# A change to a kernel

A Trainium2 kernel in raw Bass. Each change is traced through the code before it is run; then its result is given, and at the end why.

## The inputs

From the reference program:

~~~python
kernel_name = 'mk_conv_preact_d2_conv_nhwc512_r2_d96499'
~~~

The reference program's inputs, by name, type and shape:

~~~text
x: float32 [8, 48, 48, 256]
L0_conv_W_in: float32 [256, 1024]
L0_conv_conv_k: float32 [3, 3, 1, 512]
L0_conv_W_xproj: float32 [512, 40]
L0_conv_W_dt: float32 [8, 512]
L0_conv_b_dt: float32 [512]
L0_conv_A_log: float32 [16]
L0_conv_Dskip: float32 [512]
L0_conv_W_dtN: float32 [512, 16]
L0_conv_b_dtN: float32 [16]
L0_conv_ln_g: float32 [512]
L0_conv_ln_b: float32 [512]
L0_conv_W_out: float32 [512, 256]
L0_conv_b_out: float32 [256]
L1_conv_W: float32 [256, 256]
L1_conv_b: float32 [256]
~~~

## The kernel

This version passes the check below. Parts that the changes do not touch are left out, as marked.

~~~python
import itertools
from contextlib import ExitStack
import concourse.bass as bass
from concourse import mybir
F32 = mybir.dt.float32
BF16 = mybir.dt.bfloat16
ALU = mybir.AluOpType
ACT = mybir.ActivationFunctionType
B, H, W, C = 8, 48, 48, 256
D, NS, RANK = 512, 16, 8
GROUP = 8
P = 128
CH, DC = C // P, D // P
ROWS = 8
T = ROWS * W
K = H // ROWS
NT = T // P
HW = H * W
HALO = (ROWS + 2) * W
WP = W + 2
TAPS = 3
LN_EPS = GN_EPS = 1e-5
C_ROW = NS
DT_ROW = 2 * NS
XP_ROWS = DT_ROW + RANK
NWORK = 2
NHT = NT
PIECE = 4
NPIECE = NS // PIECE
BSLOTS = 3
NCOPY = 12
PRE, PRE2, POST, L1, TIN, GN1 = "pre", "pre2", "post", "l1", "tin", "gn1"
L1_SLOTS = {1: ((0, 9),), 2: ((1, 1), (2, 9)), 3: ((3, 1), (4, 9)), 4: ((5, 1),)}
L1_AT = {kc: k for k, taken in L1_SLOTS.items() for kc, _ in taken}
BOTH_AT = 9
TO_STEP = {1: 4, 9: 13}
TIN_CHUNKS = {2: (0, 1), 3: (2, 3), 4: (4, 5)}
TIN_STEPS = (0, 6)
Q = 32
NQ = P // Q
STEPS = TAPS
NBT = T * DC // 512
Y_LAG = 1
NTD = NT - 1
OWN = (10, 11,)
NWT = NS - len(OWN)
CUT = 1024
FAR = 1e30
LEAST = 1e-28
STEP_GROUPS = {
    0: ([("main", "yi2")], [(PRE, "xh2")], []),
    1: ([], [(PRE, "xh3")], []),
    2: ([], [(PRE, "cv0")], []),
    3: ([], [(PRE, "cv1")], []),
    4: ([(POST, "bt0")], [(PRE, "cv2")], []),
    5: ([(POST, "bt1")], [(PRE, "cv3")], []),
    6: ([(POST, "bt2")], [(PRE, "xp")], []),
    7: ([(PRE, "ct")], [(PRE, "dt0"), (PRE, "dt1")], []),
    8: ([], [(PRE, "dt2"), (PRE, "dt3")], []),
    10: ([], [(POST, "z0"), (POST, "z1")], []),
    11: ([], [(POST, "z2"), (POST, "z3")], []),
    12: ([], [], [(PRE, "dn")]),
    13: ([], [(PRE2, "xh0"), (POST, "wo0")], []),
    14: ([(PRE, "yi0")], [(PRE2, "xh1")], []),
    15: ([(PRE, "yi1")], [(POST, "wo1")], []),
}
def l1_step(a, h):
    return a if a == BOTH_AT else a + h
def groups(k, s):
    early, late, dve = (list(x) for x in STEP_GROUPS.get(s, ((), (), ())))
    for kc, a in L1_SLOTS.get(k, ()):
        dve += [(L1, f"l{kc}_{h}") for h in range(CH) if s == l1_step(a, h)]
        if s == TO_STEP[a]:
            early += [(L1, f"to{kc}_0"), (L1, f"to{kc}_1")]
    if k in TIN_CHUNKS and s in TIN_STEPS:
        kc = TIN_CHUNKS[k][TIN_STEPS.index(s)]
        early += [(TIN, f"ti{kc}_0"), (TIN, f"ti{kc}_1")]
    if k == 1:
        dve += {1: [(GN1, "gm1")], 2: [(GN1, "gv1")], 4: [(GN1, "b1")]}.get(s, [])
    if k == 4:
        dve += {10: [(TIN, "gm0")], 11: [(TIN, "gv0")]}.get(s, [])
    return early, dve, late
def does(b, k):
    if not isinstance(b, int):
        return {"main", PRE, PRE2, POST, L1, TIN, GN1}
    kinds = set()
    if 0 <= b < B:
        kinds.add("main")
    if 0 <= b * K + k + 1 < B * K:
        kinds.add(PRE)
    if 0 <= b * K + k + 2 < B * K:
        kinds.add(PRE2)
    if 0 <= b * K + k - 1 < B * K:
        kinds.add(POST)
    if 1 <= b <= B:
        kinds.add(GN1)
    if 1 <= b < B:
        kinds.add(L1)
    if -1 <= b < B - 1:
        kinds.add(TIN)
    return kinds
def is_first(b):
    return isinstance(b, int) and b == -1
def following(b, k):
    return (b, k + 1) if k < K - 1 else (b + 1, 0)
def preceding(b, k):
    return (b, k - 1) if k > 0 else (b - 1, K - 1)
def bank_turns():
    turns, fills = {}, [0] * NWORK
    for b in range(-1, B + 1):
        n = 0
        for k in range(K):
            for s in range(NS):
                for kind, name in itertools.chain(*groups(k, s)):
# ... lines 115 to 119 left out
                    n += 1
    return turns
TURNS = bank_turns()
def turn(b, k, name):
    back = 0
    while k < 0:
        k, back = k + K, back + 1
    if isinstance(b, int):
        return TURNS.get((b - back, k, name))
    known = {i: TURNS[i - back, k, name] for i in range(1, B - 1) if (i - back, k, name) in TURNS}
    bank, last = known[B - 2]
    growth = last - known[B - 3][1]
    assert all(known[i] == (bank, last - (B - 2 - i) * growth) for i in known)
    assert last - (B - 3) * growth >= 0
    return bank, b * growth + (last - (B - 2) * growth)
def vssm_lif_kernel(nc, x, w_in, conv_k, w_xproj, w_dt, b_dt, a_log, dskip, w_dtn, b_dtn, ln_g, ln_b,
                    w_out, b_out, w1, b1, out):
    ctx = ExitStack()
    with ctx:
        def sb(name, shape, dt=F32):
            return ctx.enter_context(nc.sbuf_tensor(name, shape, dt))
        def sem(name):
            return ctx.enter_context(nc.semaphore(name))
        ident = sb("ident", [P, P])
        group_mean = sb("group_mean", [P, P])
        win = sb("win", [P, CH, 2 * D])
# ... lines 146 to 164 left out
        b1s = sb("b1s", [P, CH])
        fire_at = sb("fire_at", [P, CH])
        b1cs = sb("b1cs", [P, CH])
        units = sb("units", [P, 2])
        half_neg = sb("half_neg", [P, 4])
        far = sb("far", [P, DC])
        img = sb("img", [P, 2, CH, HW])
        volt = sb("volt", [P, CH, HW])
        xin = sb("xin", [P, NT, C])
        xn = sb("xn", [P, 3, CH, HALO])
# ... lines 175 to 208 left out
        decay = ctx.enter_context(nc.psum_tensor("decay", [P, DC, T], F32))
        ht = ctx.enter_context(nc.psum_tensor("ht", [P, NHT, 512], F32))
        work = ctx.enter_context(nc.psum_tensor("work", [P, NWORK, 512], F32))
        brow = nc.dram_tensor("brow", [NS, T], F32).ap()
        rows_v = nc.dram_tensor("rows_of_xh", [DC, P, (H + 2) * WP], F32).ap()
# ... lines 214 to 231 left out
        s_a0 = sem("first_decay_ready")
        s_dec = [sem(f"decay_part{h}_ready") for h in range(2)]
        s_ux = sem("scan_input_without_carry")
        s_u = sem("scan_input_ready")
        s_scan0 = sem("first_scan_parts_done")
        s_scan = sem("scans_done")
        s_far = sem("first_column_set")
        s_ht = sem("states_transposed")
        s_y = sem("y_accumulated_by_dve")
        s_wt = sem("last_tile_weighed")
        s_y2 = sem("last_tile_accumulated")
        s_carry = sem("carry_saved")
        s_cs = sem("carry_decayed")
        s_lnsum = sem("ln_sums_by_dve")
        s_lnact = sem("ln_sums_by_act")
        s_lnp = sem("ln_by_pool")
        s_yn = sem("y_normed")
        s_yz = sem("y_gated")
        s_w1s = sem("w1_scaled")
        s_unit = sem("membrane_unit_doubled")
        s_kept = sem("membrane_copied")
        s_b1s = sem("l1_bias_ready")
        s_spike = sem("spikes_added")
        s_end_l = sem("last_image_l1_filled")
        s_end_f = sem("last_image_fired")
        s_end_t = sem("last_image_turned")
        s_end_o = sem("last_image_evicted")
        s_out = sem("out_tile_stored")
        s_edge = sem("xn_edge_zeroed")
        s_hold = {e: sem(f"{e}_wait_held") for e in ("pool", "act", "dve", "sp", "pe")}
        block = ctx.enter_context(nc.Block())
        def need(eng, s, value):
            if not isinstance(value, int) or value > 0:
                eng.wait_ge(s, value)
        def hold(name, eng, b):
            if not isinstance(b, int):
                eng.sem_inc(s_hold[name], 1)
        def await_filled(eng, b, k, name):
            at = turn(b, k, name)
            if at is not None:
                eng.wait_ge(filled[at[0]], at[1] + 1)
                return at[0]
        def await_emptied(eng, b, k, name):
            at = turn(b, k, name)
            if at is not None:
                eng.wait_ge(emptied[at[0]], at[1] + 1)
        def claim(pe, b, k, name):
            i, before = turn(b, k, name)
            need(pe, emptied[i], before)
            return i
        def piece_slot(k, p):
            return (NPIECE * k + p) % BSLOTS
        def piece_turn(b, k, p):
            return b * (NPIECE * K // BSLOTS) + (NPIECE * k + p) // BSLOTS
        def flat(v):
            return v.rearrange("p c t -> p (c t)")
        def weighings(q, n):
            return q * NWT + sum(m not in OWN for m in range(n))
        def img_par(b, d=0):
            return (b + d + 2) % 2
        def walk(eng, iteration):
            for k in range(2, K):
                iteration(-1, k)
            for b in range(B):
                for k in range(K):
                    iteration(b, k)
            for k in range(2):
                iteration(B, k)
        def first_x(kc):
            return st[:, :, :, :].rearrange("p j c t -> p (j c t)")[:, kc * NT * C:(kc + 1) * NT * C].rearrange(
                "p (m c) -> p m c", c=C)
        def end_spikes(kc, h):
            return xb[:, 2 * (kc % 2) + h, :]
        def end_tile(kc):
            if kc == K - 2:
                return ot[:, :, :]
            if kc == K - 1:
                return xin[:, :, :]
            return y[:, :, :, :].rearrange("p a m d -> p (a m d)")[:, kc * NT * C:(kc + 1) * NT * C].rearrange(
                "p (m c) -> p m c", c=C)
        x_v = x.rearrange("b (k r) w c -> b k (r w) c", r=ROWS)
        out_v = out.rearrange("b (k r) w c -> b k (r w) c", r=ROWS)
        @block.sync
        def _(sp):
            def load(dst, src):
                sp.dma_start(dst, src, allow_slow_non_contiguous=True).then_inc(s_w, 16)
            def load_x(b, kc, d):
                before = {0: 4 - K, 1: 2, 2: 2, 3: 3, 4: 3, 5: 4}[kc]
                await_filled(sp, b, before, f"ti{(kc - 1) % K}_1")
                sp.dma_start(xin[:, :, :], x_v[b + d, kc].rearrange("(m p) c -> p m c", p=P)).then_inc(s_xin, 16)
# ... lines 322 to 341 left out
            def store(b, kc):
                await_emptied(sp, b, L1_AT[kc], f"to{kc}_1")
                sp.dma_start(out_v[b - 1, kc].rearrange("(m p) c -> p m c", p=P),
                             ot[:, :, :]).then_inc(s_out, 16)
            def put_rows(b, k, c):
                qc = b * K + k + 1
                await_emptied(sp, b, k, f"xh{c}")
                need(sp, s_tri[c], qc * STEPS * 16)
                hold("sp", sp, b)
                kq = (k + 1) % K
                r0 = 0 if kq == 0 else TAPS - 1
                sp.dma_start(rows_v[c][:, (kq * ROWS + r0) * WP:((kq + 1) * ROWS + 2) * WP],
                             xhp[:, c % 3, r0:, :].rearrange("p r w -> p (r w)")).then_inc(s_put[c], 16)
            def get_rows(b, k, c):
                qc = b * K + k + 1
                await_filled(sp, b, k if c > 1 else k - 1, f"cv{(c - 2) % DC}")
                sp.wait_ge(s_put[c], (qc + 1) * 16)
                hold("sp", sp, b)
                top = (k + 1) % K * ROWS
                for dy in range(TAPS):
                    sp.dma_start(tri[dy * Q:(dy + 1) * Q, c % 2, :, :, :].rearrange("i g r w -> i g (r w)"),
                                 rows_v[c].rearrange("(g i) e -> i g e", i=Q)[:, :, (top + dy) * WP:(top + dy + ROWS) * WP]
                                 ).then_inc(s_tri[c], 16)
            def write_rows(b, k):
                q1 = b * K + k + 1
                await_emptied(sp, b, k, "dn")
                if "main" in does(b, k):
                    sp.wait_ge(s_bbc[piece_slot(k, NPIECE - 1)], 16 * (piece_turn(b, k, NPIECE - 1) + 1))
                hold("sp", sp, b)
                sp.dma_start(brow, xp[0:NS, :]).then_inc(s_brow, 16)
                sp.wait_ge(s_brow, 16 * (q1 + 1))
                hold("sp", sp, b)
            def load_piece(b, k, p):
                g = (b * K + k) * NPIECE + p
                need(sp, s_u, PIECE * (g + 1 - BSLOTS))
                hold("sp", sp, b)
                rows = brow[p * PIECE:(p + 1) * PIECE, :].rearrange("(o n) t -> o (n t)", o=1)
                i = piece_slot(k, p)
                sp.dma_start(bbc[:, i, :, :].rearrange("p n t -> p (n t)"),
                             rows.to_broadcast([P, PIECE * T])).then_inc(s_bbc[i], 16)
            def iteration(b, k):
                do = does(b, k)
                l1 = L1_SLOTS.get(k, ()) if L1 in do else ()
                if PRE in do:
                    put_rows(b, k, 2)
                    put_rows(b, k, 3)
                    get_rows(b, k, 2)
                if "main" in do:
                    load_piece(b, k, NPIECE - 1)
                if PRE in do:
                    get_rows(b, k, 3)
                for kc, a in l1:
                    if a == 1:
                        store(b, kc)
                if TIN in do and not is_first(b) and k in TIN_CHUNKS:
                    load_x(b, TIN_CHUNKS[k][1], 1)
                    if TIN_CHUNKS[k][1] < K - 1:
                        load_x(b, TIN_CHUNKS[k][1] + 1, 1)
                if k == 1 and TIN in do:
                    load_x(b, 0, 1)
                if PRE in do:
                    write_rows(b, k)
                    load_piece(*following(b, k), 0)
                    load_piece(*following(b, k), 1)
                for kc, a in l1:
                    if a == 9:
                        store(b, kc)
                if PRE2 in do:
                    put_rows(*following(b, k), 0)
                    put_rows(*following(b, k), 1)
                    get_rows(*following(b, k), 0)
                    get_rows(*following(b, k), 1)
                if PRE in do:
                    load_piece(*following(b, k), 2)
            walk(sp, iteration)
            for kc in range(K):
                sp.wait_ge(s_end_o, 2 * kc + 2)
                sp.dma_start(out_v[B - 1, kc].rearrange("(m p) c -> p m c", p=P), end_tile(kc)).then_inc(s_out, 16)
            sp.wait_ge(s_out, B * K * 16 + 16)
        N_W = (1 + TAPS * TAPS + 4 + 1 + 6 + 1 + 2) * 16
        @block.gpsimd
        def _(pool):
            g = nc.gpsimd
            g.memset(wdt[:, :], 0.0)
            g.memset(half_neg[:, :], -0.5)
            g.memset(far[:, :], FAR)
            g.memset(eps[:, :], LN_EPS)
            g.memset(units[:, 0:1], 0.5)
            g.memset(units[:, 1:2], 1.0)
            g.memset(ident[:, :], 0.0)
            g.memset(group_mean[:, :], 1.0 / GROUP).then_inc(s_set_pool, 1)
            pool.wait_ge(s_set_pool, 1)
            g.affine_select(out=ident[:, :], in_=ident[:, :], compare_op=ALU.not_equal, fill=1.0, base=0,
                            pattern=[[-1, P]], channel_multiplier=1)
            gm = group_mean[:, :].rearrange("p (g e) -> p g e", e=GROUP)
# ... lines 437 to 443 left out
            g.memset(xhp[:, :, :, :], 0.0).then_inc(s_set_pool, 1)
            g.memset(volt[:, :, :], 0.0).then_inc(s_set_pool, 1)
            def build_weights():
                pool.wait_ge(s_w, N_W)
                pool.wait_ge(s_set_pool, 3)
                for c in range(DC):
                    g.tensor_scalar(skip_diag[:, c, :], ident[:, :], skip[:, c:c + 1], None, ALU.mult)
                pool.wait_ge(s_set_dve, 1)
                g.tensor_tensor(conv_w[:, :, :, :].rearrange("p g t j -> p (g t) j"),
                                unit[:, :].unsqueeze(1).to_broadcast([TAPS * Q, DC * NQ * TAPS, Q]),
                                taps[:, :, :].rearrange("p g t -> p (g t)").unsqueeze(2)
                                .to_broadcast([TAPS * Q, DC * NQ * TAPS, Q]), ALU.mult).then_inc(s_set_pool, 1)
            def scale_input(w, e, b, k):
                await_emptied(pool, b, k, f"gv{w}")
                g.tensor_tensor(gn_rs[w][:, :], gn_ve[w][:, :], half_neg[:, 0:CH], ALU.pow).then_inc(s_gpl[w], 1)
                pool.wait_ge(s_gpl[w], e * 3 + 1)
                g.tensor_tensor(gn_mr[w][:, :], gn_mu[w][:, :], gn_rs[w][:, :], ALU.mult).then_inc(s_gpl[w], 1)
                pool.wait_ge(s_gpl[w], e * 3 + 2)
                hold("pool", pool, b)
                g.tensor_scalar(gn_nb[w][:, :], gn_mr[w][:, :], -1.0, 0.0, ALU.mult, ALU.add).then_inc(s_gpl[w], 1)
            def zero_edges(b, k):
                k1 = (k + 1) % K
                if k1 in (0, K - 1):
                    await_filled(pool, b, k - 1, f"z{DC - 1}")
                    hold("pool", pool, b)
                    edge = slice(0, W) if k1 == 0 else slice(HALO - W, HALO)
                    g.memset(xn[:, k1 % 3, :, edge], 0.0).then_inc(s_edge, 1)
            def scan_input(b, k, n, ahead):
# ... lines 472 to 488 left out
                if kq > 0:
                    u.then_inc(s_ux, 1)
                    pool.wait_ge(s_ux, (bq * (K - 1) + kq - 1) * NS + n + 1)
                    pool.wait_ge(s_cs, (bq * (K - 1) + kq - 1) * 2 + (1 if n < NCOPY else 2))
                    g.tensor_tensor(st[:, j, :, 0], st[:, j, :, 0], cs[:, :, n], ALU.add).then_inc(s_u, 1)
                else:
                    u.then_inc(s_u, 1)
            def decay_carry(b, k, e, lo, hi):
                pool.wait_ge(s_a0, e + 1)
                pool.wait_ge(s_carry, e * NS + hi)
                if lo == 0:
                    pool.wait_ge(s_u, (b * K + k) * NS + NCOPY)
                elif k > 1:
                    pool.wait_ge(s_u, (b * K + k) * NS)
                hold("pool", pool, b)
                g.tensor_tensor(cs[:, :, lo:hi], carry[:, :, lo:hi], a0[:, :, lo:hi], ALU.mult).then_inc(s_cs, 1)
            def accumulate_last(b, k, n, before):
                kq = (k - before) % K
                i = (b * K + k - before) * NS + n
                if n in OWN:
                    return
                if n == 0:
                    await_emptied(pool, b, k, "yi2")
                else:
                    pool.wait_ge(s_y2, i)
                pool.wait_ge(s_wt, weighings(b * K + k - before, n + 1))
                g.tensor_tensor(y[:, kq % 2, NTD, :], y[:, kq % 2, NTD, :], weighed[:, n % 2, :],
                                ALU.add).then_inc(s_y2, 1)
            def gate(b, k, c):
                p0 = (k - 1) % 2
                yg = y[:, p0, :, :].rearrange("p m d -> p (m d)").rearrange("p (c t) -> p c t", c=DC)
                await_emptied(pool, b, k, f"z{c}")
                await_emptied(pool, b, k, f"bt{((c + 1) * T - 1) // 512}")
                g.tensor_tensor(zs[:, c, :], zs[:, c, :], yg[:, c, :], ALU.mult).then_inc(s_yz, 1)
            def iteration(b, k):
                do = does(b, k)
                q0 = b * K + k - 1
                if is_first(b) and k == K - 1:
                    build_weights()
                for s in range(NS):
                    if s == 12 and k == 4 and TIN in do:
                        scale_input(0, b + 1, b, k)
                    if "main" in do:
# ... lines 532 to 535 left out
                    if s < NS - 1 and "main" in do:
                        scan_input(b, k, s + 1, 0)
                    if s == NS - 1 and PRE in do:
                        scan_input(b, k, 0, 1)
                    if s >= Y_LAG and "main" in do:
# ... lines 541 to 570 left out
        def _(act):
            a = nc.scalar
            TABLES = "natural_log_exp_and_others"
            a.preload_act_table_set(TABLES)
            def iteration(b, k):
# ... lines 576 to 578 left out
                p0, p1 = (k - 1) % 2, k1 % 2
                main, pre, post = "main" in do, PRE in do, POST in do
                def bank_copy(name, dst, cols, rows=P, view=lambda v: v, func=ACT.Copy, **kw):
                    i = await_filled(act, b, k, name)
                    if name[:2] == "ti":
                        hold("act", act, b)
                    a.activation(dst, view(work[0:rows, i, 0:cols]), func, **kw).then_inc(emptied[i], 1)
                def next_decay(s):
                    n = (s + 1) % NS
# ... lines 588 to 599 left out
                def clear_first_column():
                    await_emptied(act, b, k, f"dt{DC - 1}")
                    await_filled(act, b, k, "dn")
                    if k < K - 1:
                        act.wait_ge(s_a0, b * (K - 1) + k + 1)
                    a.activation(dt[:, p1, :, 0], far[:, :], ACT.Copy).then_inc(s_far, 1)
                def save_carry(n):
                    e = b * (K - 1) + k
                    act.wait_ge(s_scan, (b * K + k) * NS + n + 1)
                    need(act, s_cs, (e - 1) * 2 + (1 if n < NCOPY else 2))
                    hold("act", act, b)
                    a.activation(carry[:, :, n], st[:, (k * NS + n) % 3, :, T - 1], ACT.Copy).then_inc(s_carry, 1)
                def weigh(n, before):
                    kq = (k - before) % K
                    i = (b * K + k - before) * NS + n
                    if n == 0:
                        await_emptied(act, b, k - 1, "ct")
                    if n in OWN:
                        return
                    need(act, s_y2, i - 1)
                    act.wait_ge(s_ht, NT * (i + 1))
                    a.activation(weighed[:, n % 2, :], ht[:, NTD, :], ACT.Copy,
                                 scale=ct[:, kq % 2, NTD * NS + n:NTD * NS + n + 1]).then_inc(s_wt, 1)
                def first_decay():
                    e = b * (K - 1) + k
                    await_emptied(act, b, k, f"dt{DC - 1}")
                    need(act, s_cs, e * 2)
                    hold("act", act, b)
                    if isinstance(b, int) and b <= 0:
                        act.wait_ge(s_set_dve, 3)
                    for c in range(DC):
                        last = a.activation(a0[:, c, :], neg_a[:, :], ACT.Exp, scale=dt[:, p1, c, 0:1])
                    last.then_inc(s_a0, 1)
# ... lines 633 to 695 left out
                def copy_membrane(kc, h):
                    act.wait_ge(s_spike, ((b - 1) * K + kc) * CH + h + 1)
                    hold("act", act, b)
                    i = turn(b, k, f"l{kc}_{h}")[0]
                    a.activation(volt[:, h, kc * T:(kc + 1) * T], work[:, i, 0:T], ACT.Identity,
                                 bias=b1s[:, h:h + 1]).then_inc(s_kept, 1)
                def normalise_input():
                    bx, kx = following(*following(b, k))
                    act.wait_ge(s_gpl[0], bx * 3 + 3)
                    await_filled(act, b, k, f"z{DC - 1}")
                    hold("act", act, b)
                    lo = kx * T - W
                    r0, r1 = W, (HALO - W if kx == K - 1 else HALO)
                    for h in range(CH):
                        last = a.activation(xn[:, kx % 3, h, r0:r1],
                                            img[:, img_par(b, 0 if k < K - 2 else 1), h, lo + r0:lo + r1],
                                            ACT.Identity, bias=gn_nb[0][:, h:h + 1], scale=gn_rs[0][:, h:h + 1])
                    last.then_inc(s_xn, 1)
                if is_first(b) and k == K - 1:
                    act.wait_ge(s_w, N_W)
                    a.activation(neg_a[:, :], a_raw[:, :], ACT.Exp).then_inc(s_set_act, 1)
                for s in range(NS):
# ... lines 718 to 763 left out
                    if main and k < K - 1:
                        save_carry(s)
                    for kc, a0_step in (L1_SLOTS.get(k, ()) if L1 in do else ()):
                        for h in range(CH):
                            if s == l1_step(a0_step, h):
# ... lines 769 to 784 left out
        def _(dve):
            v = nc.vector
            dve.wait_ge(s_set_pool, 3)
            for dy in range(TAPS):
                last = v.tensor_copy(unit[dy * Q:(dy + 1) * Q, :], ident[dy * Q:(dy + 1) * Q, dy * Q:(dy + 1) * Q])
            last.then_inc(s_set_dve, 1)
            def build_weights():
                dve.wait_ge(s_w, N_W)
                dve.wait_ge(s_setp, 1)
                v.tensor_copy(w1t[:, :, :].rearrange("p h n -> p (h n)"), ht[:, 0, :]).then_inc(s_set_dve, 1)
                dve.wait_ge(s_set_act, 1)
                dve.wait_ge(s_set_dve, 2)
                v.tensor_scalar(neg_a[:, :], neg_a[:, :], -1.0, -LEAST, ALU.mult, ALU.min).then_inc(s_set_dve, 1)
            def channel_means(w, e):
                dve.wait_ge(s_gst[w], (e + 1) * CH * K)
                hold("dve", dve, e)
                for h in range(CH):
                    v.bn_aggr(gn_mv[w][:, h, :], gn_st[w][:, h, :]).then_inc(s_gag[w], 1)
            def group_deviation(w, e, b, k):
                i = await_filled(dve, b, k, f"gm{w}")
                mean, off, square = (work[:, i, j * CH:(j + 1) * CH] for j in range(3))
                v.tensor_copy(gn_mu[w][:, :], mean)
                v.tensor_tensor(gn_dm[w][:, :], gn_mv[w][:, :, 0], mean, ALU.subtract).then_inc(s_gdv[w], 1)
                v.tensor_tensor(off, gn_mv[w][:, :, 0], mean, ALU.subtract).then_inc(s_gdv[w], 1)
                dve.wait_ge(s_gdv[w], e * 4 + 2)
                v.tensor_tensor(square, off, gn_dm[w][:, :], ALU.mult).then_inc(s_gdv[w], 1)
                dve.wait_ge(s_gdv[w], e * 4 + 3)
                v.tensor_tensor(gn_dv[w][:, :], square, gn_mv[w][:, :, 1], ALU.add).then_inc(s_gdv[w], 1)
                dve.wait_ge(s_gdv[w], e * 4 + 4)
                dve.sem_inc(emptied[i], 1)
            def group_variance(w, b, k):
                i = await_filled(dve, b, k, f"gv{w}")
                v.tensor_scalar(gn_ve[w][:, :], work[:, i, 0:CH], GN_EPS, None, ALU.add).then_inc(emptied[i], 1)
            def fire(b, k, kc, h):
                cols = slice(kc * T, (kc + 1) * T)
                if h == 0:
                    if kc == 0:
                        dve.wait_ge(s_b1s, b)
                    await_filled(dve, b, L1_AT[kc - 1] if kc > 0 else L1_AT[K - 1] - K, f"to{(kc - 1) % K}_1")
                i = await_filled(dve, b, k, f"l{kc}_{h}")
                now = work[:, i, 0:T]
                v.scalar_tensor_tensor(out=ob[:, h, :], in0=now, scalar=fire_at[:, h:h + 1],
                                       in1=img[:, img_par(b, -1), h, cols], op0=ALU.is_ge,
                                       op1=ALU.add).then_inc(s_spike, 1)
            def result_stats(b, k, h):
                kc = (k - 1) % K
                await_emptied(dve, b, k, f"wo{h}")
                hold("dve", dve, b)
                v.bn_stats(gn_st[1][:, h, kc * 6:kc * 6 + 6],
                           img[:, img_par(b, -1 if k == 0 else 0), h, kc * T:(kc + 1) * T]).then_inc(s_gst[1], 1)
            def reset(b, k, kc, h):
                cols = slice(kc * T, (kc + 1) * T)
                dve.wait_ge(s_kept, ((b - 1) * K + kc) * CH + h + 1)
                hold("dve", dve, b)
                i = turn(b, k, f"l{kc}_{h}")[0]
                now = work[:, i, 0:T]
                v.scalar_tensor_tensor(out=volt[:, h, cols], in0=now, scalar=fire_at[:, h:h + 1], in1=volt[:, h, cols],
                                       op0=ALU.is_lt, op1=ALU.mult).then_inc(emptied[i], 1)
            def accumulate(b, k, n, before, m):
                kq = (k - before) % K
                q = b * K + k - before
                i = q * NS + n
                dve.wait_ge(s_ht, 3 * i + m + 1)
                if n == 0:
                    if m == 0:
                        await_emptied(dve, b, k - 1, "ct")
                        hold("dve", dve, b)
                    await_emptied(dve, b, k - 1, f"yi{m}")
                else:
                    dve.wait_ge(s_y, NTD * (i - 1) + m + 1)
                total = None
                if n == NS - 1:
                    need(dve, s_lnact, q * 5 - 3)
                    total = ln_sum[:, m:m + 1]
                v.scalar_tensor_tensor(out=y[:, kq % 2, m, :], in0=ht[:, m, :],
                                       scalar=ct[:, kq % 2, m * NS + n:m * NS + n + 1],
                                       in1=y[:, kq % 2, m, :], op0=ALU.mult, op1=ALU.add,
                                       accum_out=total).then_inc(s_y, 1)
            def accumulate_last(b, k, n):
                i = (b * K + k) * NS + n
                dve.wait_ge(s_ht, NT * (i + 1))
                dve.wait_ge(s_y2, i)
                v.scalar_tensor_tensor(out=y[:, k % 2, NTD, :], in0=ht[:, NTD, :],
                                       scalar=ct[:, k % 2, NTD * NS + n:NTD * NS + n + 1],
                                       in1=y[:, k % 2, NTD, :], op0=ALU.mult, op1=ALU.add).then_inc(s_y2, 1)
            def scan(b, k, n, h):
                i = (b * K + k) * NS + n
                lo, hi = ((0, CUT), (CUT, DC * T))[h]
                state = flat(st[:, (k * NS + n) % 3, :, :])
                dve.wait_ge(s_dec[h], i + 1)
                if h == 0:
                    dve.wait_ge(s_u, i + 1)
                else:
                    dve.wait_ge(s_scan0, i + 1)
                v.tensor_tensor_scan(state[:, lo:hi], flat(decay[:, :, :])[:, lo:hi], state[:, lo:hi],
                                     0.0 if h == 0 else state[:, lo - 1:lo], ALU.mult,
                                     ALU.add).then_inc((s_scan0, s_scan)[h], 1)
            def iteration(b, k):
                do = does(b, k)
                q0, q1 = b * K + k - 1, b * K + k + 1
                k1 = (k + 1) % K
                p0, p1 = (k - 1) % 2, k1 % 2
                main, pre, post = "main" in do, PRE in do, POST in do
                if is_first(b) and k == K - 1:
                    build_weights()
                for s in range(NS):
                    for h in range(2):
                        if main:
                            scan(b, k, s, h)
                        if h == 1 and L1 in do:
                            for kc, a in L1_SLOTS.get(k, ()):
                                if a == BOTH_AT and s == a + 1:
                                    reset(b, k, kc, 1)
                                if a == BOTH_AT and s == a:
                                    fire(b, k, kc, 0)
                                if a != BOTH_AT and s in (a, a + 1):
                                    fire(b, k, kc, s - a)
                        if s >= Y_LAG and main:
                            accumulate(b, k, s - Y_LAG, 0, h)
                        if s < Y_LAG and post:
                            accumulate(b, k, NS - Y_LAG + s, 1, h)
                    if main and s >= Y_LAG and s - Y_LAG in OWN:
                        accumulate_last(b, k, s - Y_LAG)
                    if s == 12 and pre:
                        jw = await_filled(dve, b, k, "dn")
                        v.scalar_tensor_tensor(out=xp[0:NS, :], in0=work[0:NS, jw, 0:T], scalar=bn_rows[:, 0:1],
                                               in1=xp[0:NS, :], op0=ALU.add, op1=ALU.mult).then_inc(emptied[jw], 1)
                    if s == 14 and post:
                        result_stats(b, k, 0)
                    if s == 0 and POST in does(*preceding(b, k)):
                        result_stats(*preceding(b, k), 1)
                    if L1 in do:
                        for kc, a in L1_SLOTS.get(k, ()):
                            if a == BOTH_AT and s == a:
                                reset(b, k, kc, 0)
                                fire(b, k, kc, 1)
                            if a != BOTH_AT and s in (a, a + 1):
                                reset(b, k, kc, s - a)
                    if TIN in do and k in TIN_CHUNKS and s - 1 in TIN_STEPS:
                        kc = TIN_CHUNKS[k][TIN_STEPS.index(s - 1)]
                        for h in range(CH):
                            await_emptied(dve, b, k, f"ti{kc}_{h}")
                            hold("dve", dve, b)
                            v.bn_stats(gn_st[0][:, h, kc * 6:kc * 6 + 6],
                                       img[:, img_par(b, 1), h, kc * T:(kc + 1) * T]).then_inc(s_gst[0], 1)
                    if k == 4 and TIN in do:
                        if s == 9:
                            channel_means(0, b + 1)
                        if s == 10:
                            group_deviation(0, b + 1, b, k)
                        if s == 11:
                            group_variance(0, b, k)
                    if k == 1 and GN1 in do:
                        if s == 0:
                            channel_means(1, b - 1)
                        if s == 1:
                            group_deviation(1, b - 1, b, k)
                        if s == 2:
                            group_variance(1, b, k)
                        if s == 4:
                            jw = await_filled(dve, b, k, "b1")
                            dve.wait_ge(s_w1s, b)
                            v.scalar_tensor_tensor(out=b1s[:, :], in0=work[:, jw, 0:CH], scalar=units[:, 0:1],
                                                   in1=b1cs[:, :], op0=ALU.mult, op1=ALU.add).then_inc(emptied[jw], 1)
                            await_emptied(dve, b, 1, "b1")
                            v.tensor_scalar(fire_at[:, :], b1s[:, :], -1.0, units[:, 1:2], ALU.mult,
                                            ALU.add).then_inc(s_b1s, 1)
            walk(dve, iteration)
            dve.wait_ge(s_b1s, B)
            for j in range(K * CH):
                kc, h = divmod(j, CH)
                cols = slice(kc * T, (kc + 1) * T)
                dve.wait_ge(s_end_l, j + 1)
                need(dve, s_end_t, 2 * (kc - 1))
                v.scalar_tensor_tensor(out=end_spikes(kc, h), in0=ht[:, j % NHT, 0:T], scalar=fire_at[:, h:h + 1],
                                       in1=img[:, img_par(B, -1), h, cols], op0=ALU.is_ge,
                                       op1=ALU.add).then_inc(s_end_f, 1)
        @block.tensor
        def _(pe):
            t = nc.tensor
            pe.wait_ge(s_set_pool, 3)
            def turn_w1():
                pe.wait_ge(s_w1, 16)
                for hi in range(CH):
                    for ho in range(CH):
                        last = t.transpose(ht[:, 0, hi * C + ho * P:hi * C + (ho + 1) * P],
                                           w1s[:, ho, hi * P:(hi + 1) * P], ident[:, :])
                last.then_inc(s_setp, 1)
            def conv(b, k, c, i):
                pe.wait_ge(s_tri[c], (b * K + k + 2) * STEPS * 16)
                hold("pe", pe, b)
                if is_first(b):
                    pe.wait_ge(s_set_dve, 2)
                    pe.wait_ge(s_set_pool, 6)
                for dx in range(TAPS):
                    for g in range(NQ):
                        last = t.matmul(work[g * Q:(g + 1) * Q, i, 0:T].rearrange("p (r w) -> p r w", w=W),
                                        conv_w[:, c * NQ + g, dx, :], tri[:, c % 2, g, :, dx:dx + W],
                                        start=dx == 0, stop=dx == TAPS - 1)
                return last
            def iteration(b, k):
                do = does(b, k)
                q0, q1 = b * K + k - 1, b * K + k + 1
                k1 = (k + 1) % K
                p0, p1 = (k - 1) % 2, k1 % 2
                main, pre = "main" in do, PRE in do
                xn0, xn1 = (k - 1) % 3, k1 % 3
                def transposes(n, before):
# ... lines 993 to 995 left out
                    for m in range(NT):
# ... lines 997 to 1004 left out
                        for c in range(DC):
                            last = t.transpose(ht[:, m, c * P:(c + 1) * P],
                                               st[:, j, c, m * P:(m + 1) * P], ident[:, :])
                        last.then_inc(s_ht, 1)
                if is_first(b) and k == K - 1:
                    turn_w1()
                for s in range(NS):
                    early, dve, late = groups(k, s)
                    for kind, name in early + [("states", "")] + dve + late:
                        if kind == "states":
# ... lines 1015 to 1018 left out
                            continue
                        if kind not in do:
                            continue
                        bc, kc = following(b, k) if kind == PRE2 else (b, k)
# ... lines 1023 to 1025 left out
                        elif name[:2] == "xh":
                            c = int(name[2:])
                            if is_first(b) and c == 0 and k < K - 1:
                                pe.wait_ge(s_w, N_W)
                                pe.wait_ge(s_set_pool, 4)
# ... lines 1031 to 1049 left out
                        elif name == "ct":
                            await_emptied(pe, b, k, "xp")
                            hold("pe", pe, b)
                            for m in range(NT):
                                last = t.transpose(work[:, i, m * XP_ROWS:(m + 1) * XP_ROWS], xp[:, m * P:(m + 1) * P],
                                                   ident[0:XP_ROWS, 0:XP_ROWS])
                        elif name[:2] == "dt":
                            c = int(name[2:])
                            await_emptied(pe, b, k, "xp")
                            last = t.matmul(work[:, i, 0:T], wdt[:, c * P:(c + 1) * P], xp[:, :], start=True, stop=True)
                        elif name == "dn":
                            await_emptied(pe, b, k, f"dt{DC - 1}")
# ... lines 1062 to 1065 left out
                        elif name[:2] == "bt":
                            pe.wait_ge(s_yn, q0 * NT + NT)
                            yn = xb[:, :, :].rearrange("p c t -> p (c t)").rearrange("p (m d) -> p m d", m=NT)
                            for o in range(4):
                                c, m = divmod(int(name[2:]) * 4 + o, NT)
                                last = t.transpose(work[:, i, o * P:(o + 1) * P], yn[:, m, c * P:(c + 1) * P],
                                                   ident[:, :])
                        elif name[:2] == "wo":
                            h = int(name[2:])
                            t.matmul(work[:, i, 0:T], ident[:, :],
                                     img[:, img_par(b, -1 if k == 0 else 0), h, (k - 1) % K * T:((k - 1) % K + 1) * T],
                                     start=True, stop=False)
                            for c in range(DC):
                                pe.wait_ge(s_yz, q0 * DC + c + 1)
                                last = t.matmul(work[:, i, 0:T], wo[:, c, h * P:(h + 1) * P], zs[:, c, :],
                                                start=False, stop=c == DC - 1)
                        elif name[:2] == "yi":
                            m = int(name[2:])
                            par = k % 2 if m == 2 else p1
                            for c in range(DC):
                                last = t.matmul(work[:, i, c * P:(c + 1) * P], xc[:, par, c, m * P:(m + 1) * P],
                                                skip_diag[:, c, :], start=True, stop=True)
                        elif name[:2] == "ti":
                            kc, h = int(name[2]), int(name[4])
                            tile = first_x(kc) if is_first(b) else xin[:, :, :]
                            pe.wait_ge(s_xin, K * 16 if is_first(b) else ((b + 1) * K + kc + 1) * 16)
                            for m in range(NT):
                                last = t.transpose(work[:, i, m * P:(m + 1) * P], tile[:, m, h * P:(h + 1) * P],
                                                   ident[:, :])
                        elif name[0] == "l":
                            kc, h = int(name[1]), int(name[3])
# ... lines 1097 to 1099 left out
                            else:
                                await_emptied(pe, b - 1, k, name)
                            t.matmul(work[:, i, 0:T], ident[:, :], volt[:, h, kc * T:(kc + 1) * T],
                                     start=True, stop=False)
                            for hi in range(CH):
                                last = t.matmul(work[:, i, 0:T], w1s[:, hi, h * P:(h + 1) * P],
                                                img[:, img_par(b, -1), hi, kc * T:(kc + 1) * T],
                                                start=False, stop=hi == CH - 1)
                        elif name[:2] == "to":
                            kc, half = int(name[2]), int(name[4])
                            pe.wait_ge(s_spike, ((b - 1) * K + kc + 1) * CH)
                            for m in ((0, 1) if half == 0 else (2,)):
                                for h in range(CH):
                                    o = (m - 2 * half) * C + h * P
                                    last = t.transpose(work[:, i, o:o + P], ob[:, h, m * P:(m + 1) * P],
                                                       ident[:, :])
                        elif name == "b1":
                            pe.wait_ge(s_gpl[1], (b - 1) * 3 + 3)
                            for ho in range(CH):
                                for hi in range(CH):
                                    last = t.matmul(work[:, i, ho:ho + 1], w1t[:, hi, ho * P:(ho + 1) * P],
                                                    gn_nb[1][:, hi:hi + 1], start=hi == 0, stop=hi == CH - 1)
                        elif name[:2] == "gm":
                            w = int(name[2])
                            e = b + 1 if w == 0 else b - 1
                            pe.wait_ge(s_gag[w], e * CH + CH)
                            last = t.matmul(work[:, i, 0:CH], group_mean[:, :], gn_mv[w][:, :, 0], start=True, stop=True)
                        elif name[:2] == "gv":
                            w = int(name[2])
                            e = b + 1 if w == 0 else b - 1
                            pe.wait_ge(s_gdv[w], e * 4 + 4)
                            last = t.matmul(work[:, i, 0:CH], group_mean[:, :], gn_dv[w][:, :], start=True, stop=True)
                        last.then_inc(filled[i], 1)
            walk(pe, iteration)
            def end_l1(j):
                kc, h = divmod(j, CH)
                need(pe, s_end_f, j - NHT + 1)
                t.matmul(ht[:, j % NHT, 0:T], ident[:, :], volt[:, h, kc * T:(kc + 1) * T], start=True, stop=False)
                for hi in range(CH):
                    last = t.matmul(ht[:, j % NHT, 0:T], w1s[:, hi, h * P:(h + 1) * P],
                                    img[:, img_par(B, -1), hi, kc * T:(kc + 1) * T],
                                    start=False, stop=hi == CH - 1)
                last.then_inc(s_end_l, 1)
            def end_turn(kc):
                pe.wait_ge(s_end_f, CH * (kc + 1))
                for half, tiles in enumerate(((0, 1), (2,))):
                    need(pe, s_end_o, 2 * (kc - 1) + half + 1)
                    for m in tiles:
                        for h in range(CH):
                            o = (m - 2 * half) * C + h * P
                            last = t.transpose(work[:, half, o:o + P], end_spikes(kc, h)[:, m * P:(m + 1) * P],
                                               ident[:, :])
                    last.then_inc(s_end_t, 1)
            pe.wait_ge(s_w1s, B)
            pe.wait_ge(s_y, B * K * NS * NTD)
            pe.wait_ge(s_wt, B * K * NWT)
            for i in range(NWORK):
                pe.wait_ge(emptied[i], 1 + max(n for bank, n in TURNS.values() if bank == i))
            for kc in range(K):
                end_l1(CH * kc)
                end_l1(CH * kc + 1)
                if kc > 0:
                    end_turn(kc - 1)
            end_turn(K - 1)
_INS = ['x', 'L0_conv_W_in', 'L0_conv_conv_k', 'L0_conv_W_xproj', 'L0_conv_W_dt', 'L0_conv_b_dt', 'L0_conv_A_log',
        'L0_conv_Dskip', 'L0_conv_W_dtN', 'L0_conv_b_dtN', 'L0_conv_ln_g', 'L0_conv_ln_b', 'L0_conv_W_out',
        'L0_conv_b_out', 'L1_conv_W', 'L1_conv_b']
_OUTS = [((B, H, W, C), 'float32')]
def kernel(**inputs):
# ... lines 1169 to 1171 left out
    from concourse.bass_utils import run_bass_kernel_spmd as _run
    nc = _bacc.Bacc("TRN2", target_bir_lowering=False, num_devices=1)
    arrays, args = {}, []
    for name in _INS:
        a = _np.ascontiguousarray(inputs[name])
        arrays[f"in_{name}_dram"] = a
        args.append(nc.dram_tensor(f"in_{name}_dram", a.shape, _mybir.dt.from_np(a.dtype), kind="ExternalInput").ap())
    for i, (shape, dtype) in enumerate(_OUTS):
        dt = _mybir.dt.from_np(_np.dtype(dtype))
        args.append(nc.dram_tensor(f"out_{i}_dram", shape, dt, kind="ExternalOutput").ap())
    vssm_lif_kernel(nc, *args)
    r = _run(nc, [arrays], core_ids=[0])
    got = tuple(r.results[0][f"out_{i}_dram"] for i in range(len(_OUTS)))
    return got[0]
~~~

## The check

Each version is built for the chip and then run in the instruction-level simulator with its race detector on. The run must end, and the outputs must be finite and agree with the reference within bounds. A version can fail by a data race, a semaphore race, a deadlock, NaN or inf, wrong values, a read of memory that it has not written, or a refusal by the build. The simulator fills memory that was never written with NaN and refuses most reads of bytes that still belong to an earlier tile.

## Change 1, to the kernel above

~~~diff
--- before.py
+++ after.py
@@ -30,12 +30,11 @@
 BSLOTS = 3
 NCOPY = 12
 PRE, PRE2, POST, L1, TIN, GN1 = "pre", "pre2", "post", "l1", "tin", "gn1"
-L1_SLOTS = {1: ((0, 9),), 2: ((1, 1), (2, 9)), 3: ((3, 1), (4, 9)), 4: ((5, 1),)}
+L1_SLOTS = {1: ((0, 5),), 2: ((1, 1), (2, 5)), 3: ((3, 1), (4, 5)), 4: ((5, 1),)}
 L1_AT = {kc: k for k, taken in L1_SLOTS.items() for kc, _ in taken}
-BOTH_AT = 9
-TO_STEP = {1: 4, 9: 13}
+TO_STEP = {1: 4, 5: 13}
 TIN_CHUNKS = {2: (0, 1), 3: (2, 3), 4: (4, 5)}
-TIN_STEPS = (0, 6)
+TIN_STEPS = (0, 3)
 Q = 32
 NQ = P // Q
 STEPS = TAPS
@@ -65,7 +64,7 @@
     15: ([(PRE, "yi1")], [(POST, "wo1")], []),
 }
 def l1_step(a, h):
-    return a if a == BOTH_AT else a + h
+    return a + h
 def groups(k, s):
     early, late, dve = (list(x) for x in STEP_GROUPS.get(s, ((), (), ())))
     for kc, a in L1_SLOTS.get(k, ()):
@@ -253,6 +252,7 @@
         s_b1s = sem("l1_bias_ready")
         s_spike = sem("spikes_added")
         s_end_l = sem("last_image_l1_filled")
+        s_end_v = sem("last_image_charged")
         s_end_f = sem("last_image_fired")
         s_end_t = sem("last_image_turned")
         s_end_o = sem("last_image_evicted")
@@ -385,6 +385,9 @@
                 if PRE in do:
                     put_rows(b, k, 2)
                     put_rows(b, k, 3)
+                if TIN in do and not is_first(b) and k in TIN_CHUNKS:
+                    load_x(b, TIN_CHUNKS[k][1], 1)
+                if PRE in do:
                     get_rows(b, k, 2)
                 if "main" in do:
                     load_piece(b, k, NPIECE - 1)
@@ -393,10 +396,8 @@
                 for kc, a in l1:
                     if a == 1:
                         store(b, kc)
-                if TIN in do and not is_first(b) and k in TIN_CHUNKS:
-                    load_x(b, TIN_CHUNKS[k][1], 1)
-                    if TIN_CHUNKS[k][1] < K - 1:
-                        load_x(b, TIN_CHUNKS[k][1] + 1, 1)
+                if TIN in do and not is_first(b) and k in TIN_CHUNKS and TIN_CHUNKS[k][1] < K - 1:
+                    load_x(b, TIN_CHUNKS[k][1] + 1, 1)
                 if k == 1 and TIN in do:
                     load_x(b, 0, 1)
                 if PRE in do:
@@ -404,7 +405,7 @@
                     load_piece(*following(b, k), 0)
                     load_piece(*following(b, k), 1)
                 for kc, a in l1:
-                    if a == 9:
+                    if a == 5:
                         store(b, kc)
                 if PRE2 in do:
                     put_rows(*following(b, k), 0)
@@ -893,11 +894,7 @@
                             scan(b, k, s, h)
                         if h == 1 and L1 in do:
                             for kc, a in L1_SLOTS.get(k, ()):
-                                if a == BOTH_AT and s == a + 1:
-                                    reset(b, k, kc, 1)
-                                if a == BOTH_AT and s == a:
-                                    fire(b, k, kc, 0)
-                                if a != BOTH_AT and s in (a, a + 1):
+                                if s in (a, a + 1):
                                     fire(b, k, kc, s - a)
                         if s >= Y_LAG and main:
                             accumulate(b, k, s - Y_LAG, 0, h)
@@ -915,10 +912,7 @@
                         result_stats(*preceding(b, k), 1)
                     if L1 in do:
                         for kc, a in L1_SLOTS.get(k, ()):
-                            if a == BOTH_AT and s == a:
-                                reset(b, k, kc, 0)
-                                fire(b, k, kc, 1)
-                            if a != BOTH_AT and s in (a, a + 1):
+                            if s in (a, a + 1):
                                 reset(b, k, kc, s - a)
                     if TIN in do and k in TIN_CHUNKS and s - 1 in TIN_STEPS:
                         kc = TIN_CHUNKS[k][TIN_STEPS.index(s - 1)]
@@ -954,9 +948,12 @@
             for j in range(K * CH):
                 kc, h = divmod(j, CH)
                 cols = slice(kc * T, (kc + 1) * T)
+                now = ht[:, j % NHT, 0:T]
                 dve.wait_ge(s_end_l, j + 1)
+                v.tensor_tensor(now, now, volt[:, h, cols], ALU.add).then_inc(s_end_v, 1)
                 need(dve, s_end_t, 2 * (kc - 1))
-                v.scalar_tensor_tensor(out=end_spikes(kc, h), in0=ht[:, j % NHT, 0:T], scalar=fire_at[:, h:h + 1],
+                dve.wait_ge(s_end_v, j + 1)
+                v.scalar_tensor_tensor(out=end_spikes(kc, h), in0=now, scalar=fire_at[:, h:h + 1],
                                        in1=img[:, img_par(B, -1), h, cols], op0=ALU.is_ge,
                                        op1=ALU.add).then_inc(s_end_f, 1)
         @block.tensor
@@ -1134,11 +1131,10 @@
             def end_l1(j):
                 kc, h = divmod(j, CH)
                 need(pe, s_end_f, j - NHT + 1)
-                t.matmul(ht[:, j % NHT, 0:T], ident[:, :], volt[:, h, kc * T:(kc + 1) * T], start=True, stop=False)
                 for hi in range(CH):
                     last = t.matmul(ht[:, j % NHT, 0:T], w1s[:, hi, h * P:(h + 1) * P],
                                     img[:, img_par(B, -1), hi, kc * T:(kc + 1) * T],
-                                    start=False, stop=hi == CH - 1)
+                                    start=hi == 0, stop=hi == CH - 1)
                 last.then_inc(s_end_l, 1)
             def end_turn(kc):
                 pe.wait_ge(s_end_f, CH * (kc + 1))
~~~

### Trace

1. The hunks, in order.
   - Constants: `L1_SLOTS` second entries move from step 9 to 5; `BOTH_AT` goes; `TO_STEP` becomes `{1: 4, 5: 13}`; `TIN_STEPS` becomes `(0, 3)`.
   - `l1_step` always returns `a + h`.
   - New semaphore `s_end_v`.
   - SP: the first `load_x` of a TIN step moves ahead of `get_rows(b, k, 2)`; the store test becomes `a == 5`.
   - DVE: `fire` and `reset` of the second chunk run at s = 5 and 6, one half each.
   - DVE tail: an in-place add of `volt` into `ht`, a wait, then the compare.
   - PE tail: the identity matmul of `volt` goes; `start=hi == 0`.

2. Names. `BOTH_AT` was used in `l1_step` and in the DVE `iteration`; both uses are rewritten. ACT's printed code calls `l1_step(a0_step, h)`, which still exists. Omitted ACT lines 769 to 784 and 718 to 763 could hold other uses, but nothing printed shows one.

3. Bank order of the work banks. `groups(k, s)` feeds both PE and `bank_turns`, so the assignment moves with the emission. Lines 115 to 119 are left out; `n += 1` suggests alternation over NWORK = 2. A fill of a bank needs the previous tenant emptied by `claim`.
   - Step 5 at k = 1: early `bt1`, late `cv3`, dve `l0_0`. PE emits early, states, then `dve + late`, where `groups` returns `early, dve, late` with the local names swapped in position: the returned second list is the L1 list. So the order is `bt1`, states, `l0_0`, `cv3`.
   - Step 6: `bt2`, states, `l0_1`, `xp`.
   - With `TIN_STEPS` 3, `ti` fills at step 3: `ti3_0, ti3_1` at k = 3, then states, then `cv1`.

4. Does the new order make a cycle on DVE? DVE at s = 5: `scan` both halves, `fire(kc, 0)` after scan h = 1, accumulates, then `reset(kc, 0)`. Fire waits `filled` for `l{kc}_0`. PE's `l0_0` follows the states of step 5, `transposes(n, before)`; which n that is lies on omitted lines 1015 to 1018, but slots at a = 1 use the same placement: `l` at s = 1, fire at s = 1 after scan h = 1. PE at step 5 thus needs nothing later from DVE than it needed at step 1, apart from the bank claim. The claim of `l0_0` needs its bank's previous tenant: with alternation that is two fills back, `cv2`; it and `bt1`, the fill just before, are both emptied by ACT or by Pool. `bt1` depends on `yn`, already needed at step 4. This closes on the printed lines, save ACT's own order, which is left out.

5. Is `l0_1` held behind `reset(kc, 0)`? `l0_0` and `l0_1` are separated by `cv3` and `bt2`. If alternate, `l0_0` bank i, `cv3` 1−i, `bt2` i, which must wait for `reset(kc, 0)` at DVE s = 5. That reset waits `s_kept`, raised by ACT's `copy_membrane`, which waits `s_spike` from `fire`. ACT runs `copy_membrane` at `s == l1_step`, thus at step 5 for h = 0. PE at step 6 waiting for DVE step 5 is forward progress. PE's states at step 6 come after early `bt2`; DVE step 5's accumulate waits `s_ht` of n = 4, whose transposes must precede. In the a = 1 slots: `l` at 1, then step 2 `cv0`, with `l1_1`; and the step-4 early `to` group follows. With `bt2` early in step 6 the states of step 6 are delayed until reset at step 5, whose accumulate of n = 4 comes before reset. If step-6 states are those of n = 5 or earlier with n = 4 in step 5 or before, it closes. For n = 4 in step 6 there would be a cycle, yet then the a = 1 `fire` analog would be relevant only with an early group at step 2. At k = 3 a = 1, the early groups near are none at 2 and `ti3` at 3: `l3_0` (s 1), `xh3`, `l3_1` (s 2), `cv0`, then early `ti3_0` at step 3. Its bank, two back, is `l3_1`, emptied by reset at DVE s = 2. The lag of the states lies on omitted lines; DVE's `accumulate(s - Y_LAG)` at s needs scan s−1 only, and PE transposing s−1 at step s is the natural reading.

6. `to` at 13: `TO_STEP[5] = 13` keeps the old step. PE waits `s_spike >= ((b−1)·6 + kc + 1)·2`, met by DVE s = 6. `ob` reuse: next `fire` h = 0 awaits `filled` of `to{kc−1}_1` at `L1_AT[kc−1]`: kc = 1 at k = 2 s = 1 awaits `to0_1` at k = 1 s = 13. Kc = 2 at k = 2 s = 5 awaits `to1_1`, which PE emits early at step 4. That is before `l2_0`. It closes.

7. Kc = 2 at k = 2: `to1` early at step 4 with `bt0`; `emptied` of `to1_0`, `to1_1` is done by ACT writing `ot`. `store(b, 1)` on SP stays before `write_rows`; `store(b, 2)` after. The `ot` writer's wait on the preceding store lies on omitted lines, while the `to` steps are unchanged at 4 and 13, so those timings do not move.

8. `load_x` moved. At k = 2: `load_x(b, 1, 1)` awaits `filled` of `ti0_1` at before = 2, step 0 of k = 2. It is now ahead of `get_rows(b, k, 2)`, which awaits `cv0` at k, step 2. PE's `ti0_1` at step 0 needs `s_xin` for chunk 0, loaded at k = 1, and the `put_rows` before it await `xh2`, `xh3` at steps 0 and 1. No later SP work is needed by those. The next load (chunk 2) awaits `ti1_1` at k = 2, now step 3: PE needs chunk 1 loaded, done earlier. It sits after `get_rows(b, k, 3)`, which awaits `cv1`, step 3. `ti1` early in step 3 precedes `cv1` on PE. `cv0`, `cv1` need `get_rows` 0 and 1 of the previous trip. `cv2` at step 4 needs `get_rows` 2; no cycle. `store(b, 1)` awaits `to1_1` at step 4 before chunk 2's load, fine. `s_xin` thresholds follow load order 1, 2, unchanged.

9. `img` and GN statistics. DVE `bn_stats` for kc at `s − 1 in TIN_STEPS`, i.e. s = 1 and 4; it awaits `emptied` of `ti`. At k = 4, s = 4 precedes `channel_means` at s = 9. ACT or another evacuator writes `img`, and `TIN_STEPS` is presumably read there; not printed.
   - Does `ti` overwrite an `img` half still in use? `ti` fills parity b+1, which equals parity b−1, whose columns are read by L1. Chunk kc = 1 at k = 2 now lands at step 3 rather than 6. `fire` of image b−1 for kc = 1 runs at k = 2, s = 1 and 2: `l1_1` is filled at PE step 2, before `ti1` at step 3, and `fire(1, 1)` at DVE s = 2 reads `img` columns of chunk 1, h = 1.

10. The evacuator of `ti1_h` writes those columns. PE: `l1_0` (step 1), `xh3`, `l1_1` (step 2), `cv0`, then `ti1_0`, `ti1_1`. Under alternation `ti1_0` takes the bank of `l1_1`, so its claim awaits `reset(1, 1)`, which follows `fire(1, 1)` in completion: `reset` waits `s_kept`, behind `s_spike`. So the write of chunk 1 is ordered after the read. Chunk 3 at k = 3 repeats this with kc = 3. Chunk 5 at k = 4, kc = 5 also. Chunk 0 at k = 2 step 0: kc = 0 fired at k = 1, s = 5, 6. Chunk 2 at k = 3 step 0: kc = 2 fired at k = 2. Chunk 4 at k = 4 step 0: kc = 4 fired at k = 3. All earlier. `l` matmuls read on PE before `ti`.

11. `volt`: `l` reads it by PE; `copy_membrane` writes after the spike, `reset` in place; the next image's `l` awaits `emptied(b − 1, k, name)`. Unchanged.

12. Tail. PE for j = 0, 1, 2 fills `ht` banks 0, 1, 2 with W1·img only, start on hi = 0. DVE waits `s_end_l >= j + 1`, adds `now` (PSUM) and `volt` (SBUF) into `now`: one PSUM input, fp32 output, legal. `s_end_v` rises; the wait `>= j + 1` covers the same-engine read. `s_end_f` follows, and PE's fill of j + 3 needs `s_end_f >= j + 1`. The bank is held for the whole DVE pair.
   - Who orders `volt` for this new DVE read? Its last writer is `reset` on DVE itself, at b = B−1, k ≤ 4; PE's earlier `emptied` waits cover all bank turns, and `s_end_l` follows those, so completion is carried transitively.
   - The value: the old sum was volt + W1·img in PSUM; the new one is equal up to fp32 rounding order. Spike thresholds may flip only at ties of rounding.
   - In the main path identity accumulation remains.

13. The weighing. Riskiest is the earlier `ti` write of `img` against `fire`, closed by the claim of the shared bank, and bank sequencing under new steps, whose `turn` asserts concern constant growth per image; counts per trip are unchanged. The total fills per image are the same, so growth holds. The forecast is a pass; the residue is the left-out ACT order around steps 3 to 6.

Verdict before the run: it passes the check (chance of passing: 73 in 100).

### Result

The version passed the check. It also gave the right result on a Trainium2 chip.

## Why change 1 passed

A near version deadlocked:

~~~text
DeadlockException: Deadlock detected!
simulate(): machine quiescent with 14 timeline(s) still parked — deadlock:
  Core 0: PE waits for SP, SP waits for PE.
  Core 0: PE is stuck at I-34431 (Matmult, kernel.py:1089): x_tile_loaded (Sem110) is 112 and must be >= 128. SP I-242 (DMACopy, kernel.py:321) would add 16, but comes 4 instructions after I-237, where SP is stuck; 40 more instructions would add to it.
  Core 0: SP is stuck at I-237 (EventSemaphore, just before kernel.py:362): work_bank1_filled (Sem107) is 38 and must be >= 40. PE I-34433 (Matmult, kernel.py:1089) would add 1, but comes 2 instructions after I-34431, where PE is stuck; 756 more instructions would add to it.
[cut]
~~~

From that version to this one:

~~~diff
--- before.py
+++ after.py
@@ -386,4 +386,7 @@
                     put_rows(b, k, 2)
                     put_rows(b, k, 3)
+                if TIN in do and not is_first(b) and k in TIN_CHUNKS:
+                    load_x(b, TIN_CHUNKS[k][1], 1)
+                if PRE in do:
                     get_rows(b, k, 2)
                 if "main" in do:
@@ -394,8 +397,6 @@
                     if a == 1:
                         store(b, kc)
-                if TIN in do and not is_first(b) and k in TIN_CHUNKS:
-                    load_x(b, TIN_CHUNKS[k][1], 1)
-                    if TIN_CHUNKS[k][1] < K - 1:
-                        load_x(b, TIN_CHUNKS[k][1] + 1, 1)
+                if TIN in do and not is_first(b) and k in TIN_CHUNKS and TIN_CHUNKS[k][1] < K - 1:
+                    load_x(b, TIN_CHUNKS[k][1] + 1, 1)
                 if k == 1 and TIN in do:
                     load_x(b, 0, 1)
~~~

The tightest place is the first `load_x` of a TIN trip. Change 1 sets `TIN_STEPS = (0, 3)`, so at k = 2 PE emits `ti1_0` and `ti1_1` early in step 3, ahead of the late group `cv1`. PE first waits on `s_xin` for chunk 1. On SP, `get_rows(b, k, 3)` waits for `cv1` filled, so a load placed behind it closes a cycle.

The near version had that order. Its PE waits for 128 while the count is 112. By `((b + 1) * K + kc + 1) * 16`, 128 is b = 0, chunk 1. SP waits for bank 1 to reach 40 from 38. I-34433 closes `ti1_0` and would give 39, so `cv1` is likely the fill that gives 40.

Here `load_x(b, TIN_CHUNKS[k][1], 1)` stands after the two `put_rows` and before `get_rows(b, k, 2)`. Its own wait is on `ti0_1`, step 0, and the `put_rows` wait on `xh2` and `xh3`, steps 0 and 1, all before step 3 on PE. It also stands before `store(b, kc)`, which waits on `to1_1` at step 4 when L1 runs. In the starting kernel `ti1` was at step 6, after `cv1` and `to1`, so the later load was safe. The rule comes from the code's queue orders, and the message confirms it.

The trace in hindsight. The forecast was right. Step 8 decided it: the load waits on "`ti0_1` at before = 2, step 0", and "`ti1` early in step 3 precedes `cv1` on PE". It did not say that the old place would deadlock, and step 13 ranked the `img` write as riskiest instead. Step 4 is false: "both emptied by ACT or by Pool"; the PSUM page gives GpSimd no access to PSUM, so Pool empties no work bank. Its order for DVE at s = 5 is also loose: the loop over `h` runs the accumulate of m = 0 between the two scans, before `fire(kc, 0)`; only that of m = 1 comes after. Steps 3, 4, 5, 7, 9 and 10 lean on left-out lines (bank alternation, lag of the states, evacuators). The pass settles in the simulator that the lag gives no cycle and that the in-place tail add stays within bounds.

To carry over. When a load's consumer moves to an earlier step, list every wait ahead of that load on its issuing queue and check that none of them needs, directly or through another engine, work that the consumer's engine emits at or after the consumer's new place.
